# Start-up sequence reordered, with batch 0's query rows built on chip instead of through DRAM

A Trainium2 kernel in raw Bass, reviewed for correctness before it was run.

## The reference

~~~python
import numpy as np
import jax
import jax.numpy as jnp
def _softmax(x, axis=-1):
    return jax.nn.softmax(x, axis=axis)
def _gelu(x):
    return jax.nn.gelu(x, approximate=True)
def _silu(x):
    return jax.nn.silu(x)
def _sigmoid(x):
    return jax.nn.sigmoid(x)
def _layernorm(x, axis=-1, eps=1e-05):
    m = jnp.mean(x, axis=axis, keepdims=True)
    v = jnp.var(x, axis=axis, keepdims=True)
    return (x - m) / jnp.sqrt(v + eps)
def _scatter_add(tgt, idx, src, axis=0):
    return tgt.at[idx].add(src)
def _segment_sum(src, seg, n):
    return jax.ops.segment_sum(src, seg, n)
kernel_name = 'mk_flamingo_gated_d1_seqx_r8_65a035'
def setup_inputs(seed: int=0):
    np.random.seed(seed)
    _w = jnp.asarray
    def _rec_inputs():
        import jax
        import jax.numpy as jnp
        _rk = jax.random.key(seed)
        x = -0.0002928 + 1 * jax.random.normal(jax.random.fold_in(_rk, 1), (4, 512, 128), jnp.float32)
        _lenS = 512 - jax.random.randint(jax.random.fold_in(_rk, 7), (4,), 0, max(1, 512 // 4) + 1, jnp.int32)
        _lenS2 = 77 - jax.random.randint(jax.random.fold_in(_rk, 8), (4,), 0, max(1, 77 // 4) + 1, jnp.int32)
        _ctx_1024P = jax.random.normal(jax.random.fold_in(_rk, 11), (4, 16, 128), jnp.float32)
        _ctx_1024c = jax.random.dirichlet(jax.random.fold_in(_rk, 511), 0.3 * jnp.ones((16,), jnp.float32), (4, 77))
        _ctx_1024t = jnp.einsum('bsk,bkd->bsd', _ctx_1024c, _ctx_1024P)
        _ctx_1024t = _ctx_1024t * jax.lax.rsqrt(jnp.mean(jnp.square(_ctx_1024t)) + 1e-12) * 0.953939
        ctx_1024 = 4.13588e-05 + 0.999923 * (_ctx_1024t + 0.3 * jax.random.normal(jax.random.fold_in(_rk, 611), (4, 77, 128), jnp.float32))
        _g = jax.random.normal(jax.random.fold_in(_rk, 9001), (2, 1), jnp.float32)
        _g = jnp.sign(_g) * jnp.maximum(jnp.abs(_g), 1.0) + (_g == 0) * 1.0
        g_xattn = _g[0]
        g_ffn = _g[1]
        return (x, ctx_1024, g_xattn, g_ffn)
    x, ctx_1024, g_xattn, g_ffn = _rec_inputs()
    def _L0_xattn_setup():
        import jax, jax.numpy as jnp
        import numpy as np
        HIDDEN = 128
        NUM_HEADS = 16
        HEAD_DIM = HIDDEN // NUM_HEADS
        key = jax.random.key(seed)
        k1, k2, k3, k4, k5, k6 = jax.random.split(key, 6)
        B, SQ, SKV = (4, 128, 256)
        s = HIDDEN ** (-0.5)
        return {'xq': jax.random.normal(k1, (B, SQ, HIDDEN), jnp.float32), 'xkv': jax.random.normal(k2, (B, SKV, HIDDEN), jnp.float32), 'Wq': jax.random.normal(k3, (HIDDEN, HIDDEN), jnp.float32) * s, 'Wkv': jax.random.normal(k4, (2 * HIDDEN, HIDDEN), jnp.float32) * s, 'Wout': jax.random.normal(k5, (HIDDEN, HIDDEN), jnp.float32) * s, 'bout': jax.random.normal(k6, (HIDDEN,), jnp.float32) * 0.01}
    _L0_xattn_all = _L0_xattn_setup()
    _L0_xattn_in = {k: v for k, v in _L0_xattn_all.items() if k in ('Wq', 'Wkv', 'Wout', 'bout')}
    del _L0_xattn_all
    def _L0_ffn_setup():
        import jax, jax.numpy as jnp
        import numpy as np
        D_MODEL, D_FF, N_EXPERTS, TOP_K = (128, 512, 8, 2)
        key = jax.random.key(seed)
        k0, k1, k2, k3 = jax.random.split(key, 4)
        x = jax.random.normal(k0, (2, 256, D_MODEL), dtype=jnp.float32)
        Wg = jax.random.normal(k1, (D_MODEL, N_EXPERTS), dtype=jnp.float32) * 0.02
        W1 = jax.random.normal(k2, (N_EXPERTS, D_MODEL, D_FF), dtype=jnp.float32) * 0.02
        b1 = jnp.zeros((N_EXPERTS, D_FF), dtype=jnp.float32)
        W2 = jax.random.normal(k3, (N_EXPERTS, D_FF, D_MODEL), dtype=jnp.float32) * 0.02
        b2 = jnp.zeros((N_EXPERTS, D_MODEL), dtype=jnp.float32)
        return {'x': x, 'Wg': Wg, 'W1': W1, 'b1': b1, 'W2': W2, 'b2': b2}
    _L0_ffn_all = _L0_ffn_setup()
    _L0_ffn_in = {k: v for k, v in _L0_ffn_all.items() if k in ('Wg', 'W1', 'b1', 'W2', 'b2')}
    del _L0_ffn_all
    return {'x': x, 'ctx_1024': ctx_1024, 'g_xattn': g_xattn, 'g_ffn': g_ffn, 'L0_xattn_Wq': _L0_xattn_in['Wq'], 'L0_xattn_Wkv': _L0_xattn_in['Wkv'], 'L0_xattn_Wout': _L0_xattn_in['Wout'], 'L0_xattn_bout': _L0_xattn_in['bout'], 'L0_ffn_Wg': _L0_ffn_in['Wg'], 'L0_ffn_W1': _L0_ffn_in['W1'], 'L0_ffn_b1': _L0_ffn_in['b1'], 'L0_ffn_W2': _L0_ffn_in['W2'], 'L0_ffn_b2': _L0_ffn_in['b2']}
def reference(x, ctx_1024, g_xattn, g_ffn, L0_xattn_Wq, L0_xattn_Wkv, L0_xattn_Wout, L0_xattn_bout, L0_ffn_Wg, L0_ffn_W1, L0_ffn_b1, L0_ffn_W2, L0_ffn_b2):
    import jax
    import jax.numpy as jnp
    def _L0_xattn_ref(xq, xkv, Wq, Wkv, Wout, bout):
        import jax, jax.numpy as jnp
        import numpy as np
        HIDDEN = 128
        NUM_HEADS = 16
        HEAD_DIM = HIDDEN // NUM_HEADS
        B, SQ, H = xq.shape
        SKV = xkv.shape[1]
        scale = HEAD_DIM ** (-0.5)
        q = (xq @ Wq.T).reshape(B, SQ, NUM_HEADS, HEAD_DIM)
        kv = (xkv @ Wkv.T).reshape(B, SKV, 2, NUM_HEADS, HEAD_DIM)
        k, v = (kv[:, :, 0], kv[:, :, 1])
        att = jax.nn.softmax(jnp.einsum('bxhd,byhd->bhxy', q, k) * scale, axis=-1)
        x = jnp.einsum('bhxy,byhd->bxhd', att, v).reshape(B, SQ, H)
        return x @ Wout.T + bout
    def _L0_ffn_ref(x, Wg, W1, b1, W2, b2):
        import jax, jax.numpy as jnp
        import numpy as np
        D_MODEL, D_FF, N_EXPERTS, TOP_K = (128, 512, 8, 2)
        B = x.shape[:-1]
        xs = x.reshape(-1, x.shape[-1])
        T = xs.shape[0]
        gate_logits = xs @ Wg
        weights, sel = jax.lax.top_k(gate_logits, TOP_K)
        weights = jax.nn.softmax(weights.astype(jnp.float32), axis=1).astype(x.dtype)
        h = jax.nn.relu(jnp.einsum('td,edf->etf', xs, W1) + b1[:, None, :])
        out_e = jnp.einsum('etf,efd->etd', h, W2) + b2[:, None, :]
        tok = jnp.arange(T)
        picked = out_e[sel, tok[:, None]]
        out = jnp.einsum('tk,tkd->td', weights, picked)
        return out.reshape(*B, x.shape[-1])
    x = x + jnp.tanh(g_xattn[0]) * _L0_xattn_ref(_layernorm(x, axis=-1), ctx_1024, L0_xattn_Wq, L0_xattn_Wkv, L0_xattn_Wout, L0_xattn_bout)
    x = x + jnp.tanh(g_ffn[0]) * _L0_ffn_ref(_layernorm(x, axis=-1), L0_ffn_Wg, L0_ffn_W1, L0_ffn_b1, L0_ffn_W2, L0_ffn_b2)
    return x
_drawn_inputs = setup_inputs
def setup_inputs(seed=0):
    import zlib
    import numpy as np
    out = dict(_drawn_inputs(seed))
    spreads = {'L0_ffn_b1': (0.0, 0.435), 'L0_ffn_b2': (0.0, 0.1)}
    factors = {'L0_xattn_bout': 5.188}
    for name, (base, spread) in spreads.items():
        noise = np.random.default_rng([zlib.crc32(name.encode()), seed]).standard_normal(out[name].shape)
        drawn = base * np.exp(spread * noise) if base else spread * noise
        out[name] = jnp.asarray(drawn.astype(out[name].dtype))
    for name, factor in factors.items():
        out[name] = (out[name] * factor).astype(out[name].dtype)
    return out
~~~

## The kernel before

This version passed the check below.

Parts that the change does not touch are left out, as marked.

~~~python
from contextlib import ExitStack
import numpy as np
import concourse.bass as bass
from concourse import mybir
P = 128
B, S, D = 4, 512, 128
KEYS, HEADS, HD = 77, 16, 8
T = S // P
TILES = B * T
GRP = 4
GROUPS = HEADS // GRP
QD = GRP * HD
UNITS = HEADS // (2 * GRP)
HK = HEADS * KEYS
CH = -(-HK // P)
CROWS = [min(P, HK - P * c) for c in range(CH)]
H0 = [P * c // KEYS for c in range(CH)]
CHEADS = 3
VW = HD + 1
NMIN = 64
PTG = [range(0, 4), range(4, 8), range(8, CH)]
E, F, KF = 8, 512, 4
TOK = B * S
REG = TOK + P
PADROW = E * REG
ROWW = D + 1
NOWHERE = 1 << 20
NT = (2 * TOK + E * (P - 1)) // P
PARCELS = [(T * b, T) for b in range(B - 1)] + [(TILES - T, T // 2), (TILES - T // 2, T // 2)]
R = 6
U = 3
_names = [("ident", P), ("upper", P), ("ones", P), ("kmask", GRP), ("klow", 1), ("vmask", CH * CHEADS), ("ebase", E),
          ("expert", E), ("le", E * E), ("tile", NT * E), ("tile128", NT)]
CC, _o = {}, 0
for _n, _w in _names:
    CC[_n] = (_o, _o + _w)
    _o += _w
CW = _o
def constants():
    c = np.zeros((P, CW), np.float32)
    put = lambda n, a: c.__setitem__((slice(None), slice(*CC[n])), np.asarray(a, np.float32).reshape(-1, CC[n][1] - CC[n][0]))
    p = np.arange(P)
    put("ident", np.eye(P))
    put("upper", p[:, None] < p[None, :])
    put("ones", np.ones((P, P)))
    put("kmask", p[:, None] % QD // HD == np.arange(GRP))
    put("klow", np.where(p[:, None] >= P // 2, -1, 0))
    head = (P * np.arange(CH)[None, :, None] + p[:, None, None]) // KEYS
    want = np.array(H0)[None, :, None] + np.arange(CHEADS)
    put("vmask", (head == want) & (head < HEADS))
    put("ebase", np.tile(REG * np.arange(E), (P, 1)))
    put("expert", np.tile(np.arange(E), (P, 1)))
    put("le", np.tile((np.arange(E)[None, :] <= np.arange(E)[:, None]).reshape(-1), (P, 1)))
    put("tile", np.tile(np.repeat(np.arange(NT), E), (P, 1)))
    put("tile128", np.tile(P * np.arange(NT), (P, 1)))
    ids = 2 * (P * np.arange(TILES)[None, :, None] + p[:, None, None]) + np.arange(2)
    i = np.concatenate([ids.reshape(P, -1), np.zeros((P, D)), np.full((P, 1), NOWHERE)], 1)
    return c, i.astype(np.int32)
def flamingo(nc, x, ctx, g_x, g_f, wq, wkv, wout, bout, wg, w1, b1, w2, b2, cf, ci, out):
    f32, f32r, bf16, i32 = mybir.dt.float32, mybir.dt.float32r, mybir.dt.bfloat16, mybir.dt.int32
    ALU, ACT, AX = mybir.AluOpType, mybir.ActivationFunctionType, mybir.AxisListType.X
    ds = bass.ds
    PE, DVE = mybir.EngineType.PE, mybir.EngineType.DVE
    st = ExitStack()
    with st:
        sb = lambda n, s, d=f32: st.enter_context(nc.sbuf_tensor(n, s, d))
        pb = lambda n, s, d=f32: st.enter_context(nc.psum_tensor(n, s, d))
        sem = lambda n: st.enter_context(nc.semaphore(n))
        rows_dram = nc.dram_tensor("rows_by_expert", [PADROW + P, ROWW], f32, kind="Internal").ap()
        q_dram = nc.dram_tensor("q_parts_dram", [B, 2, P, S], f32, kind="Internal").ap()
        y_dram = nc.dram_tensor("expert_results", [2 * TOK, D], f32, kind="Internal").ap()
        cst = sb("cst", [P, CW])
        cint = sb("cint", [P, 2 * TILES + ROWW], i32)
        C = lambda n: cst[:, CC[n][0]:CC[n][1]]
# ... lines 75 to 85 left out
        b1_in = sb("b1_in", [E * KF, P])
        w2_sb = sb("w2_sb", [P, E, KF, D])
        b2_bc = sb("b2_bc", [P, E, D])
        x_sb = sb("x_sb", [P, TILES, D])
        xb = sb("xb", [P, TILES, D])
        x1 = sb("x1", [P, TILES, D])
        ctx_sb = sb("ctx_sb", [KEYS, B, D])
        ctxT = sb("ctxT", [P, B, 3, KEYS])
        wk_rep = sb("wk_rep", [P, GROUPS, 4, QD])
        k_high = sb("k_high", [P, GROUPS * KEYS], f32r)
        k_rows = sb("k_rows", [P, GROUPS * KEYS], f32r)
        kblk = sb("kblk", [P, B, HK], f32r)
        q_parts = sb("q_parts", [P, 2, S], f32r)
        q_rows = sb("q_rows", [P, 2, GROUPS, S], f32r)
        vblk = sb("vblk", [P, B, CH, NMIN])
        stat1, mv1, rs1 = sb("stat1", [P, T, 6]), sb("mv1", [P, TILES, 2]), sb("rs1", [P, TILES])
        stat2, mv2, rs2 = sb("stat2", [P, T, 6]), sb("mv2", [P, TILES, 2]), sb("rs2", [P, TILES])
        half1, half2 = sb("half1", [P, TILES]), sb("half2", [P, TILES])
        guess = sb("guess", [P, 2, T])
        newton = sb("newton", [P, T])
        xn = sb("xn", [P, T, D])
        xnT = sb("xnT", [P, S])
        smax = sb("smax", [P, 2, HEADS])
        dif = sb("dif", [P, 2, HK])
# ... lines 110 to 146 left out
        acc, res = xb, x_sb
        sc_ps = pb("sc_ps", [P, 4, 512])
        pt_ps = pb("pt_ps", [P, 2, 512])
        o_ps = pb("o_ps", [P, 512])
        m_ps = pb("m_ps", [P, 512])
        up_ps = sc_ps[:, 0:U, :]
        xt_ps, y_ps = pt_ps[:, 0, 0:P], pt_ps[:, 1, 0:D]
        ld_id, ld_c, ld_w, ld_g, ld_wg, ld_e = (sem(n) for n in ("ld_id", "ld_c", "ld_w", "ld_g", "ld_wg", "ld_e"))
        ld_b1 = sem("ld_b1")
        w1_ready = sem("w1_ready")
        wout_done = sem("wout_done")
        counts_done = sem("counts_done")
        ld_x = [sem(f"ld_x{b}") for b in range(B)]
        ld_ctx = sem("ld_ctx")
        q_high = sem("q_high")
        k_hi = sem("k_hi")
        q_out = sem("q_out")
        q_in = [sem("q_in0"), sem("q_in1")]
        root1, root2 = sem("root1"), sem("root2")
        seed1, seed2 = sem("seed1"), sem("seed2")
        set_p = sem("set_p")
        tanh_done = sem("tanh_done")
        d = sem("d")
        xn_done = sem("xn_done")
        xs_done = sem("xs_done")
        id_done = sem("id_done")
        m_full = sem("m_full")
        m_read = sem("m_read")
        k_done = sem("k_done")
        xb_done = sem("xb_done")
# ... lines 177 to 206 left out
        def tile(i, c):
            return i * R + c, c % U, c % R, i + c // R
        def freed(g):
            return g - 1 if g < B else B - 2
        def at_parcel(g):
            n, k = PARCELS[g]
            return slice(n % T, n % T + k), slice(n, n + k)
        def sent(g):
            return scat[g % 2], 16 * 2 * sum(PARCELS[h][1] for h in range(g % 2, g + 1, 2))
        PREP = ["xn", "q", "ctx", "b1", "k", "v"]
        AHEAD = {(0, 0): [("stats1", 2)], (0, 1): [("xn", 1)], (0, 2): [("q", 1)], (1, 1): [("k", 1)], (2, 1): [("v", 1)], (2, 2): [("norm1", 2)]}
        BEHIND = {(0, 0): ["attn"], (1, 2): ["out"], (2, 1): ["norm2"], (2, 2): ["xs"], (3, 0): ["logit"], (3, 1): ["route"],
                  (3, 2): ["rank"]}
        g = B - 1
        LAST = {(0, 0): [("attn", g - 1)], (0, 1): [("out", g - 1)], (1, 1): [("norm2", g - 1)], (1, 2): [("xs", g - 1)],
                (2, 0): [("logit", g - 1)], (2, 1): [("route", g - 1), ("attn", g)], (2, 2): [("rank", g - 1), ("out", g)],
                (3, 0): [("norm2", g)], (3, 2): [("xs", g)]}
        FINISH = [("attn", g + 1), ("out", g + 1), ("logit", g), ("norm2", g + 1), ("route", g), ("xs", g + 1), ("logit", g + 1),
                  ("rank", g), ("route", g + 1), ("rank", g + 1)]
        def slot_steps(n, k):
            b, t = divmod(n, T)
            if b == B - 1:
                return LAST.get((t, k), [])
            return ([(s, b + at) for s, at in AHEAD.get((t, k), []) if b + at < B] +
                    ([(s, b - 1) for s in BEHIND.get((t, k), [])] if b else []))
        order = [("w", 0)] + [(s, 0) for s in PREP]
        for n in range(TILES):
            for k in range(3):
                order += slot_steps(n, k)
        order += FINISH
        M = {s: i + 1 for i, s in enumerate(s for s in order + [("count", 0)] if s[0] not in ("stats1", "norm1", "norm2", "route"))}
        def tail(queue, e):
            row = queue.value_load(tbi[0:1, 2, e:e + 1], min_val=REG * e, max_val=REG * e + TOK)
            queue.dma_start(rows_dram[ds(row, P), :], cint[:, 2 * TILES:].bitcast(f32)).then_inc(padded, 16)
        @block.sync
        def _(sp):
            sp.dma_start(x_sb[:, 0:T, :], x[0].rearrange("(t p) d -> p t d", p=P)).then_inc(ld_x[0], 16)
            sp.dma_start(ident, cf[:, 0:P]).then_inc(ld_id, 16)
            sp.dma_start(cst[:, P:], cf[:, P:]).then_inc(ld_c, 16)
            sp.dma_start(ctx_sb[:], ctx.rearrange("b k d -> k b d")).then_inc(ld_ctx, 16)
            sp.dma_start(wg_sb[:, 0:E], wg).then_inc(ld_wg, 16)
            sp.dma_start(b1_in[:], b1.rearrange("e (k p) -> (e k) p", k=KF)).then_inc(ld_b1, 16)
            for b in range(1, B):
                sp.dma_start(x_sb[:, T * b:T * b + T, :], x[b].rearrange("(t p) d -> p t d", p=P)).then_inc(ld_x[b], 16)
            def spread_q(b):
                sp.wait_ge(m_read, M["q", b])
                sp.dma_start(q_dram[b].rearrange("h p s -> p h s"), q_parts[:].bitcast(f32)).then_inc(q_out, 16)
                sp.wait_ge(q_out, 16 * (b + 1))
                if b >= 2:
                    sp.wait_ge(sc_full, UNITS * T * (b - 1))
                for k in range(4):
                    sp.dma_start(q_rows[QD * k:QD * k + QD, b % 2, :, :].bitcast(f32),
                                 q_dram[b, k % 2].rearrange("(g r) s -> r g s", r=QD)).then_inc(q_in[b % 2], 16)
            spread_q(0)
            sp.dma_start(w1_sb[:, :, 0:F], w1.rearrange("e d f -> d e f")).then_inc(ld_e, 16)
            for k in range(KF):
                sp.dma_start(w2_sb[:, :, k, :], w2[:, k * P:k * P + P, :].rearrange("e f d -> f e d")).then_inc(ld_e, 16)
            sp.dma_start(b2_bc[:].rearrange("p e d -> p (e d)"), b2.rearrange("e f -> (e f)").rearrange("(o n) -> o n", o=1).to_broadcast([P, E * D])).then_inc(ld_e, 16)
            for b in range(1, B):
                spread_q(b)
            pad = cint[:, 2 * TILES:].bitcast(f32)
            sp.wait_ge(ld_c, 32)
            sp.dma_start(rows_dram[PADROW:PADROW + P, :], pad).then_inc(padded, 16)
# ... lines 270 to 300 left out
        def _(pe):
            def use(step):
                if M[step] > 1:
                    pe.wait_ge(m_read, M[step] - 1)
            def misc(name, b):
                if name in ("stats1", "norm1", "norm2", "route"):
                    return
                if name == "rank":
                    pe.wait_ge(cast_done, b + 1)
                    use((name, b))
                    lo, n = PARCELS[b][0] % T, PARCELS[b][1]
                    rk = m_ps[:, 0:n * E]
                    pe.matmul(rk, upper_b[:], ohb[:, lo:lo + n, :].rearrange("p t e -> p (t e)"), start=True, stop=False, skip_group_check=True)
                    for k in range(1, n):
                        pe.matmul(rk[:, k * E:], ones_b[:], ohb[:, lo:lo + n - k, :].rearrange("p t e -> p (t e)"),
                                  start=False, stop=False, skip_group_check=True)
                    for k in range(n):
                        mm = pe.matmul(rk[:, k * E:k * E + E], ones_b[:], carryb[:], start=False, stop=k == n - 1, skip_group_check=True)
                    mm.then_inc(m_full, 1)
                    return
                use((name, b))
                if name == "ctx":
                    pe.wait_ge(ld_ctx, 16)
                    for k in range(B):
                        mm = pe.transpose(m_ps[:, k * KEYS:k * KEYS + KEYS], ctx_sb[:, k, :], ident[0:KEYS, 0:KEYS])
                elif name == "b1":
                    pe.wait_ge(ld_b1, 16)
                    mm = pe.transpose(m_ps[:, 0:E * KF], b1_in[:], ident[0:E * KF, 0:E * KF])
                elif name == "k":
                    for g in range(GROUPS):
                        mm = pe.matmul(m_ps[:, g * KEYS:g * KEYS + KEYS], wk_rep[:, g, :, :].rearrange("p a b -> p (a b)"),
                                       ctxT[:, b, 0, :], start=True, stop=True, skip_group_check=True)
                elif name == "v":
                    if b == 0:
                        pe.wait_ge(set_p, 3)
                    for c in range(CH):
                        o = P * c % KEYS
                        mm = pe.matmul(m_ps[0:P, c * CHEADS * HD:c * CHEADS * HD + NMIN], ctxT[:, b, :, :].rearrange("p r k -> p (r k)")[:, o:o + P],
                                       wvT[:, H0[c] * HD:H0[c] * HD + NMIN], start=True, stop=True, skip_group_check=True)
                elif name in ("xn", "attn", "xs"):
                    if name == "attn":
                        pe.wait_ge(o_read, sum(PARCELS[b]))
                    else:
                        pe.wait_ge(xn_done if name == "xn" else xs_done, b + 1)
                    src = {"xn": xn, "attn": attn, "xs": xs}[name]
                    ts = slice(0, T) if name == "xn" else at_parcel(b)[0]
# ... lines 347 to 350 left out
                elif name == "out":
# ... lines 352 to 354 left out
                    for t in range(ts.start, ts.stop):
                        mm = pe.matmul(m_ps[:, t * P:t * P + P], attnT[:, t * P:t * P + P], wT[:, D:], start=True, stop=True, skip_group_check=True)
                elif name == "logit":
                    if b == 0:
                        pe.wait_ge(ld_wg, 16)
                    ts = at_parcel(b)[0]
                    for t in range(ts.start, ts.stop):
                        mm = pe.matmul(m_ps[:, t * NMIN:t * NMIN + NMIN], xsT[:, t * P:t * P + P], wg_sb[:], start=True, stop=True, skip_group_check=True)
                mm.then_inc(m_full, 1)
            def scores(n):
                b, t = divmod(n, T)
                if t == 0:
                    pe.wait_ge(q_in[b % 2], 16 * 4 * (b // 2 + 1))
                    pe.wait_ge(k_done, b + 1)
                for u in range(UNITS):
                    i = n * UNITS + u
                    if i >= 2:
                        pe.wait_ge(sc_read, i - 1)
                    for g in range(2):
                        h = (2 * u + g) * GRP * KEYS
                        mm = pe.matmul(sc_ps[:, 2 * (i % 2) + g, 0:GRP * KEYS], q_rows[:, b % 2, 2 * u + g, t * P:t * P + P],
                                       kblk[:, b, h:h + GRP * KEYS], start=True, stop=True)
                    mm.then_inc(sc_full, 1)
            def turn_probs(n):
                pe.wait_ge(pr_done, n + 1)
                for g, cs in enumerate(PTG):
# ... lines 381 to 383 left out
                    for k, c in enumerate(cs):
                        mm = pe.transpose(pt_ps[0:CROWS[c], i % 2, k * P:k * P + P], prob[:, n % 2, c * P:c * P + CROWS[c]], ident)
                    mm.then_inc(pt_full, 1)
            def values(n):
                b, t = divmod(n, T)
                if n >= 1:
                    pe.wait_ge(o_read, n)
                if t == 0:
                    pe.wait_ge(m_read, M["v", b])
                for g, cs in enumerate(PTG):
                    pe.wait_ge(pt_read, n * len(PTG) + g + 1)
                    for c in cs:
                        mm = pe.matmul(o_ps[:, H0[c] * VW:H0[c] * VW + NMIN], pT[0:CROWS[c], n % 2, c * P:c * P + P],
                                       vblk[0:CROWS[c], b, c, :],
                                       start=c == 0, stop=c == CH - 1, skip_group_check=True)
                mm.then_inc(pv_done, 1)
            pe.wait_ge(ld_id, 16)
            pe.wait_ge(ld_w, 48)
            for k in range(4):
                mm = pe.transpose(m_ps[:, k * D:k * D + D], w_in[:, k, :], ident)
            mm.then_inc(m_full, 1)
            for name in PREP:
                misc(name, 0)
            scores(0)
            def slot_of(n, k):
                for step in slot_steps(n, k):
                    misc(*step)
            for n in range(TILES):
                if n + 1 < TILES:
                    scores(n + 1)
                slot_of(n, 0)
                turn_probs(n)
# ... lines 416 to 421 left out
            pe.wait_ge(cast_done, len(PARCELS) + 1)
            pe.matmul(m_ps[:, 0:E], ones_b[:], carryb[:], start=True, stop=True).then_inc(m_full, 1)
            def x_turn(i, c):
                j, u, r, w = tile(i, c)
                pe.wait_ge(x_tile[r], 16 * (w + 1))
                if c:
                    pe.wait_ge(xt_read, j)
                pe.transpose(xt_ps, xg[:, r, 0:D], ident).then_inc(xt_full, 1)
            def up(i, c):
                j, u, r, w = tile(i, c)
# ... lines 432 to 435 left out
                for k in range(KF):
                    mm = pe.matmul(up_ps[:, u, k * P:k * P + P], w1_now[:, u, k * P:k * P + P], xgT[:, u, :],
                                   start=True, stop=True, skip_group_check=True)
                mm.then_inc(up_full, 1)
            def down(i, c, ex):
                j, u, r, w = tile(i, c)
# ... lines 442 to 444 left out
                for k in range(KF):
                    mm = pe.matmul(y_ps, hT[:, u, k * P:k * P + P], w2_sb[:, ds(ex, 1), k, :], start=k == 0, stop=k == KF - 1)
                mm.then_inc(dn_full, 1)
            def step(i, c, ex, turn=True):
                if turn:
                    x_turn(i, c + 1)
# ... lines 451 to 470 left out
        @block.scalar
        def _(act):
            act.dma_start(w_in[:, 0, :], wq).then_inc(ld_w, 16)
            act.dma_start(w_in[:, 1:3, :], wkv.rearrange("(k o) i -> o k i", k=2)).then_inc(ld_w, 16)
            act.dma_start(w_in[:, 3, :], wout).then_inc(ld_w, 16)
            act.dma_start(cint[:], ci).then_inc(ld_c, 16)
            act.dma_start(gates[:, 0:1], g_x.rearrange("(o n) -> o n", o=1).to_broadcast([P, 1])).then_inc(ld_g, 16)
            act.dma_start(gates[:, 1:2], g_f.rearrange("(o n) -> o n", o=1).to_broadcast([P, 1])).then_inc(ld_g, 16)
            act.dma_start(bo[:], bout.rearrange("(o n) -> o n", o=1).to_broadcast([P, D])).then_inc(ld_g, 16)
            act.wait_ge(ld_g, 48)
            act.activation(tg[:], gates[:], ACT.Tanh).then_inc(tanh_done, 1)
            def misc(name, b):
                if name not in ("ctx", "b1", "k", "q", "xn", "attn", "xs", "logit"):
                    return
                act.wait_ge(m_full, M[name, b])
                if name == "k":
                    if b:
                        act.wait_ge(m_read, M["k", b - 1])
                    act.activation(k_high[:], m_ps[:, 0:GROUPS * KEYS], ACT.Copy).then_inc(k_hi, 1)
                elif name == "q":
                    if b:
                        act.wait_ge(q_out, 16 * b)
                    act.activation(q_parts[:, 0, :], m_ps[:], ACT.Copy).then_inc(q_high, 1)
                elif name == "ctx":
                    for k in range(3):
                        a = act.activation(ctxT[:, :, k, :], m_ps[:, 0:B * KEYS].rearrange("p (b k) -> p b k", k=KEYS), ACT.Copy)
                    a.then_inc(m_read, 1)
                elif name == "b1":
                    act.activation(w1_sb[:, :, F:], m_ps[:, 0:E * KF].rearrange("p (e k) -> p e k", k=KF), ACT.Copy).then_inc(m_read, 1)
                elif name == "logit":
                    if b:
                        act.wait_ge(slots_done, freed(b) + 1)
                    ts = at_parcel(b)[0]
                    act.activation(lg[:, ts, :], m_ps[:, 0:T * NMIN].rearrange("p (t n) -> p t n", n=NMIN)[:, ts, 0:E], ACT.Copy).then_inc(m_read, 1)
                else:
                    dst = {"xn": xnT, "attn": attnT, "xs": xsT}[name]
                    ts = slice(0, T) if name == "xn" else at_parcel(b)[0]
                    w = slice(ts.start * P, ts.stop * P)
                    act.activation(dst[:, w], m_ps[:, w], ACT.Copy).then_inc(m_read, 1)
            def exps(n):
                act.wait_ge(sc_read, UNITS * (n + 1))
# ... lines 512 to 514 left out
            def evac(n):
                if n >= 2:
                    act.wait_ge(pv_done, n - 1)
                for g, cs in enumerate(PTG):
                    i = n * len(PTG) + g
                    act.wait_ge(pt_full, i + 1)
                    full = [c for c in cs if CROWS[c] == P]
                    w = len(full) * P
                    o = cs[0] * P
                    a = act.activation(pT[:, n % 2, o:o + w], pt_ps[:, i % 2, 0:w], ACT.Copy)
                    if len(full) < len(cs):
                        r = CROWS[-1]
                        a = act.activation(pT[0:r, n % 2, o + w:o + w + P], pt_ps[0:r, i % 2, w:w + P], ACT.Copy)
                    a.then_inc(pt_read, 1)
            for name in PREP:
                misc(name, 0)
            exps(0)
            def slot_of(n, k):
                for step in slot_steps(n, k):
                    misc(*step)
            for n in range(TILES):
                slot_of(n, 0)
                evac(n)
                slot_of(n, 1)
                if n + 1 < TILES:
                    exps(n + 1)
                slot_of(n, 2)
            for step in FINISH:
                misc(*step)
            act.wait_ge(counts_done, 1)
            for e in range(1, E, 2):
                tail(act, e)
            act.activation(wts[:, 0, :], gap[:], ACT.Exp).then_inc(exp_w, 1)
            def x_copy(i, c):
                j, u, r, w = tile(i, c)
                act.wait_ge(xt_full, j + 1)
                if c >= U:
                    act.wait_ge(up_full, j - U + 1)
                act.activation(xgT[:, u, :], xt_ps, ACT.Copy).then_inc(xt_read, 1)
            def relu(i, c):
                j, u, r, w = tile(i, c)
# ... lines 556 to 576 left out
        def _(dve):
# ... lines 578 to 582 left out
            def read_m(ins):
                ins.then_inc(m_read, 1)
            def stats(n, src, stat, mv, half, rs, seeded):
                for t in range(n):
# ... lines 587 to 594 left out
                do(dve.tensor_single_scalar(a.bitcast(i32), v.bitcast(i32), 1, ALU.logical_shift_right))
                dve.tensor_scalar(rs.bitcast(i32), a.bitcast(i32), -1.0, float(0x5F3759DF), ALU.mult, ALU.add).then_inc(seeded, 1)
            def roots(n, half, y):
                v = guess[:, 0, 0:n]
# ... lines 599 to 607 left out
            def bt(a, b):
                return a[:, T * b:T * b + T]
            def stats1(b):
                dve.wait_ge(ld_x[b], 16)
                if b:
                    dve.wait_ge(seed1, b)
                stats(T, bt(x_sb, b), stat1, bt(mv1, b), bt(half1, b), bt(rs1, b), seed1)
            def misc(name, b):
                if name == "stats1":
                    stats1(b)
                elif name == "norm1":
                    dve.wait_ge(root1, b + 1)
                    if b:
                        dve.wait_ge(m_full, M["xn", b - 1])
                    normalised(T, xn, bt(x_sb, b), bt(mv1, b), bt(rs1, b), xn_done)
                elif name == "k":
                    dve.wait_ge(k_hi, b + 1)
                    if b:
                        dve.wait_ge(k_done, b)
                    dve.scalar_tensor_tensor(k_rows[:], k_high[:].bitcast(f32), C("klow"), m_ps[:, 0:GROUPS * KEYS],
                                             ALU.mult, ALU.add).then_inc(m_read, 1)
                elif name == "q":
                    dve.wait_ge(q_high, b + 1)
                    dve.tensor_tensor(q_parts[:, 1, :], m_ps[:], q_parts[:, 0, :].bitcast(f32), ALU.subtract).then_inc(m_read, 1)
                elif name == "v":
                    dve.wait_ge(m_full, M[name, b])
                    v = vblk[:, b, :, 0:CHEADS * VW].rearrange("p c (h w) -> p c h w", w=VW)
                    read_m(dve.tensor_tensor(v[:, :, :, 0:HD], m_ps[:, 0:CH * CHEADS * HD].rearrange("p (c h w) -> p c h w", h=CHEADS, w=HD),
                                             C("vmask").rearrange("p (c h) -> p c h", c=CH).unsqueeze(3).to_broadcast([P, CH, CHEADS, HD]), ALU.mult))
                elif name == "out":
# ... lines 638 to 641 left out
                    dve.tensor_tensor(x1[:, al, :].rearrange("p t d -> p (t d)"), m_ps[:, w],
                                      xb[:, al, :].rearrange("p t d -> p (t d)"), ALU.add).then_inc(m_read, 1)
                    dve.wait_ge(m_read, M[name, b])
                    if b:
                        dve.wait_ge(seed2, b)
                    stats(PARCELS[b][1], x1[:, al, :], stat2, mv2[:, al, :], half2[:, al], rs2[:, al], seed2)
                elif name == "norm2":
# ... lines 649 to 654 left out
                    if b:
                        dve.wait_ge(m_full, M["xs", freed(b)])
                        dve.wait_ge(rows_done, freed(b) + 1)
                    normalised(PARCELS[b][1], xs[:, ts, :], x1[:, al, :], mv2[:, al, :], rs2[:, al], xs_done)
                elif name == "route":
                    ts, al = at_parcel(b)
                    n = PARCELS[b][1]
                    dve.wait_ge(m_read, M["logit", b])
                    for t in range(ts.start, ts.stop):
                        last = dve.max(top[:, t, :], lg[:, t, :])
# ... lines 665 to 681 left out
                elif name == "rank":
# ... lines 683 to 685 left out
                    dve.tensor_tensor(pos[:, ts, :], m_ps[:, 0:n * E].rearrange("p (t e) -> p t e", e=E),
                                      C("ebase").unsqueeze(1).to_broadcast([P, n, E]), ALU.add).then_inc(m_read, 1)
                    dve.wait_ge(m_read, M[name, b])
                    for k in range(2):
                        last = dve.tensor_tensor(posk[:, k, ts, :], oh[:, k, ts, :], pos[:, ts, :], ALU.mult)
# ... lines 691 to 694 left out
                    dve.tensor_copy(slot[:, :, ts], slotf[:, :, ts]).then_inc(slots_done, 1)
            def softmax(n):
                for u in range(UNITS):
                    i = n * UNITS + u
# ... lines 699 to 704 left out
                    o = dif[:, n % 2, u * 2 * GRP * KEYS:(u + 1) * 2 * GRP * KEYS].rearrange("p (g h k) -> p g h k", g=2, k=KEYS)
                    dve.tensor_tensor(o, s, m.unsqueeze(3).to_broadcast([P, 2, GRP, KEYS]), ALU.subtract).then_inc(sc_read, 1)
            def normalise(n):
                b, t = divmod(n, T)
                dve.wait_ge(pv_done, n + 1)
                if t == 0 and b:
                    dve.wait_ge(m_full, M["attn", b - 1])
                ov = o_ps[:, 0:HEADS * VW].rearrange("p (h w) -> p h w", w=VW)
                do(dve.reciprocal(rsum[:], ov[:, :, HD]))
                dve.tensor_tensor(attn[:, t, :].rearrange("p (h w) -> p h w", w=HD), ov[:, :, 0:HD],
                                  rsum[:].unsqueeze(2).to_broadcast([P, HEADS, HD]), ALU.mult).then_inc(o_read, 1)
            do(dve.memset(carry[:], 0.0))
            stats1(0)
            dve.wait_ge(m_full, 1)
            dve.tensor_scalar(wT[:, 0:D], m_ps[:, 0:D], float(HD) ** -0.5, None, ALU.mult)
            dve.tensor_copy(wk_rep[:], m_ps[:, D:2 * D].rearrange("p (g r) -> p g r", g=GROUPS).unsqueeze(2).to_broadcast([P, GROUPS, 4, QD]))
            dve.tensor_copy(wvT[:, 0:D], m_ps[:, 2 * D:3 * D])
            read_m(dve.tensor_copy(wT[:, D:], m_ps[:, 3 * D:]))
            misc("norm1", 0)
            stats1(1)
            misc("q", 0)
            dve.wait_ge(ld_c, 32)
            misc("k", 0)
            dve.wait_ge(set_p, 3)
            for b in range(B):
                last = dve.tensor_copy(vblk[:, b, :, 0:CHEADS * VW].rearrange("p c (h w) -> p c h w", w=VW)[:, :, :, HD],
                                       C("vmask").rearrange("p (c h) -> p c h", c=CH))
            do(last)
            misc("v", 0)
            misc("norm1", 1)
            dve.tensor_copy(upper_b[:], C("upper"))
            do(dve.tensor_copy(ones_b[:], C("ones")))
            softmax(0)
            def slot_of(n, k):
                for step in slot_steps(n, k):
                    misc(*step)
            for n in range(TILES):
                slot_of(n, 0)
                if n + 1 < TILES:
                    softmax(n + 1)
                slot_of(n, 1)
                normalise(n)
                slot_of(n, 2)
            for step in FINISH:
                misc(*step)
            dve.tensor_copy(carryb[:], carry[:]).then_inc(cast_done, 1)
            dve.wait_ge(m_full, M["count", 0])
            cnt = m_ps[:, 0:E]
            dve.tensor_tensor(tbi[:, 2, :], cnt, C("ebase"), ALU.add).then_inc(counts_done, 1)
            do(dve.tensor_scalar(tbi[:, 0, :], cnt, float(P - 1), None, ALU.add))
            do(dve.tensor_single_scalar(tbi[:, 1, :], tbi[:, 0, :], 7, ALU.logical_shift_right))
# ... lines 756 to 767 left out
            dve.tensor_scalar(first_row[:], tj[:, 3, :], float(PADROW), None, ALU.min)
            dve.tensor_scalar(tile_expert[:], tj[:, 0, :], float(E - 1), None, ALU.min).then_inc(tab_done, 1)
            dve.wait_ge(exp_w, 1)
            do(dve.tensor_scalar(wts[:, 1, :], wts[:, 0, :], 1.0, None, ALU.add))
            do(dve.reciprocal(wts[:, 1, :], wts[:, 1, :]))
            do(dve.tensor_scalar(wts[:, 2, :], wts[:, 1, :], tg[:, 1:2], None, ALU.mult))
            dve.tensor_tensor(wts[:, 3, :], wts[:, 0, :], wts[:, 2, :], ALU.mult).then_inc(wts_done, 1)
            dve.wait_ge(tab_done, 1)
            dve.wait_ge(ld_e, 16 * (2 + KF))
# ... lines 777 to 781 left out
            def result(i, c, ex):
                j, u, r, w = tile(i, c)
                dve.wait_ge(dn_full, j + 1)
                if c >= R:
                    dve.wait_ge(y_out[r], 16 * w)
                dve.tensor_tensor(yt[:, r, :].unsqueeze(1), y_ps.unsqueeze(1), b2_bc[:, ds(ex, 1), :], ALU.add).then_inc(y_done, 1)
            def step(i, c, ex, ahead):
                weights(i, c + 2, ahead)
# ... lines 790 to 816 left out
        def _(pool):
# ... lines 818 to 825 left out
            def k_block(b):
                pool.wait_ge(m_read, M["k", b])
                pool.tensor_tensor(kblk[:, b, :].rearrange("p (g h k) -> p g h k", g=GROUPS, k=KEYS),
                                   k_rows[:].bitcast(f32).rearrange("p (g k) -> p g k", g=GROUPS).unsqueeze(2).to_broadcast([P, GROUPS, GRP, KEYS]),
                                   C("kmask").unsqueeze(1).unsqueeze(3).to_broadcast([P, GROUPS, GRP, KEYS]), ALU.mult).then_inc(k_done, 1)
            def newton_root(b, seeded, half, rs, rooted):
                pool.wait_ge(seeded, b + 1)
# ... lines 833 to 842 left out
            def with_bias(b):
                pool.wait_ge(ld_x[b], 16)
                pool.tensor_tensor(xb[:, T * b:T * b + T, :], x_sb[:, T * b:T * b + T, :],
                                   tbo[:].unsqueeze(1).to_broadcast([P, T, D]), ALU.add).then_inc(xb_done, 1)
            def prepare(g):
                ts, al = at_parcel(g)
# ... lines 849 to 867 left out
            k_block(0)
            pool.wait_ge(tanh_done, 1)
            done(pool.tensor_scalar(tbo[:], bo[:], tg[:, 0:1], None, ALU.mult))
            pool.wait_ge(m_read, M["w", 0])
            pool.tensor_scalar(wT[:, D:], wT[:, D:], tg[:, 0:1], None, ALU.mult).then_inc(wout_done, 1)
            for b in range(B):
                with_bias(b)
# ... lines 875 to 893 left out
            def ids(i, c):
# ... lines 895 to 898 left out
                at = xg[:, r, D:ROWW].bitcast(i32)
                pool.tensor_tensor(dest[:, r:r + 1], at, cint[:, 2 * TILES:2 * TILES + 1], ALU.add).then_inc(id_done, 1)
            def y_send(i, c):
                j, u, r, w = tile(i, c)
# ... lines 903 to 906 left out
                pool.indirect_dma_start(out=y_dram, out_offset=bass.IndirectOffsetOnAxis(ap=dest[:, r:r + 1], axis=0),
                                        in_=yt[:, r, :], in_offset=None, bounds_check=bound, oob_is_err=False).then_inc(y_out[r], 16)
            last, bound = pool.alloc_register("last_result"), pool.alloc_register("bound")
            pool.reg_mov(last, 2 * TOK - 2)
# ... lines 911 to 923 left out
_INS = ["x", "ctx_1024", "g_xattn", "g_ffn", "L0_xattn_Wq", "L0_xattn_Wkv", "L0_xattn_Wout", "L0_xattn_bout",
        "L0_ffn_Wg", "L0_ffn_W1", "L0_ffn_b1", "L0_ffn_W2", "L0_ffn_b2"]
_OUTS = [((B, S, D), "float32")]
def kernel(**inputs):
# ... lines 928 to 934 left out
    for name, a in given + list(zip(("constants", "integers"), constants())):
        arrays[f"in_{name}_dram"] = a
        args.append(nc.dram_tensor(f"in_{name}_dram", a.shape, _mybir.dt.from_np(a.dtype), kind="ExternalInput").ap())
    for i, (shape, dtype) in enumerate(_OUTS):
        dt = _mybir.dt.from_np(_np.dtype(dtype))
        args.append(nc.dram_tensor(f"out_{i}_dram", shape, dt, kind="ExternalOutput").ap())
# ... lines 941 to 944 left out
~~~

## The change

The change shortens the path to the first score matmul. Batch 0's queries no longer travel through `q_dram`. A replicated weight `wq_rep` lets four matmuls write each head group's query, repeated over four row blocks, straight into the four idle `sc_ps` banks, and ACT and DVE split it into high and low parts in `q_rows`. The context and `xn` transposes use the idle `pt_ps` banks, so they no longer queue for `m_ps`. The tanh and `norm1(1)` steps move behind the work that the first scores need, and `stats1(1)` moves behind the `wq_rep` copy and `misc("k", 0)`.

~~~diff
--- before.py
+++ after.py
@@ -28,9 +28,9 @@
 NT = (2 * TOK + E * (P - 1)) // P
 PARCELS = [(T * b, T) for b in range(B - 1)] + [(TILES - T, T // 2), (TILES - T // 2, T // 2)]
 R = 6
 U = 3
-_names = [("ident", P), ("upper", P), ("ones", P), ("kmask", GRP), ("klow", 1), ("vmask", CH * CHEADS), ("ebase", E),
+_names = [("ident", P), ("upper", P), ("ones", P), ("kmask", GRP), ("klow", 1), ("qlow", 1), ("vmask", CH * CHEADS), ("ebase", E),
           ("expert", E), ("le", E * E), ("tile", NT * E), ("tile128", NT)]
 CC, _o = {}, 0
 for _n, _w in _names:
     CC[_n] = (_o, _o + _w)
@@ -43,8 +43,9 @@
     put("ident", np.eye(P))
     put("upper", p[:, None] < p[None, :])
     put("ones", np.ones((P, P)))
     put("kmask", p[:, None] % QD // HD == np.arange(GRP))
+    put("qlow", np.where(p[:, None] // QD % 2, -1, 0))
     put("klow", np.where(p[:, None] >= P // 2, -1, 0))
     head = (P * np.arange(CH)[None, :, None] + p[:, None, None]) // KEYS
     want = np.array(H0)[None, :, None] + np.arange(CHEADS)
     put("vmask", (head == want) & (head < HEADS))
@@ -91,8 +92,9 @@
         x1 = sb("x1", [P, TILES, D])
         ctx_sb = sb("ctx_sb", [KEYS, B, D])
         ctxT = sb("ctxT", [P, B, 3, KEYS])
         wk_rep = sb("wk_rep", [P, GROUPS, 4, QD])
+        wq_rep = sb("wq_rep", [P, GROUPS, 4, QD])
         k_high = sb("k_high", [P, GROUPS * KEYS], f32r)
         k_rows = sb("k_rows", [P, GROUPS * KEYS], f32r)
         kblk = sb("kblk", [P, B, HK], f32r)
         q_parts = sb("q_parts", [P, 2, S], f32r)
@@ -157,8 +159,12 @@
         wout_done = sem("wout_done")
         counts_done = sem("counts_done")
         ld_x = [sem(f"ld_x{b}") for b in range(B)]
         ld_ctx = sem("ld_ctx")
+        f_full = sem("f_full")
+        f_copy = sem("f_copy")
+        wq_done = sem("wq_done")
+        f_rows = sem("f_rows")
         q_high = sem("q_high")
         k_hi = sem("k_hi")
         q_out = sem("q_out")
         q_in = [sem("q_in0"), sem("q_in1")]
@@ -212,10 +218,9 @@
             n, k = PARCELS[g]
             return slice(n % T, n % T + k), slice(n, n + k)
         def sent(g):
             return scat[g % 2], 16 * 2 * sum(PARCELS[h][1] for h in range(g % 2, g + 1, 2))
-        PREP = ["xn", "q", "ctx", "b1", "k", "v"]
-        AHEAD = {(0, 0): [("stats1", 2)], (0, 1): [("xn", 1)], (0, 2): [("q", 1)], (1, 1): [("k", 1)], (2, 1): [("v", 1)], (2, 2): [("norm1", 2)]}
+        AHEAD = {(0, 1): [("xn", 1), ("stats1", 2)], (0, 2): [("q", 1)], (1, 1): [("k", 1)], (2, 1): [("v", 1)], (2, 2): [("norm1", 2)]}
         BEHIND = {(0, 0): ["attn"], (1, 2): ["out"], (2, 1): ["norm2"], (2, 2): ["xs"], (3, 0): ["logit"], (3, 1): ["route"],
                   (3, 2): ["rank"]}
         g = B - 1
         LAST = {(0, 0): [("attn", g - 1)], (0, 1): [("out", g - 1)], (1, 1): [("norm2", g - 1)], (1, 2): [("xs", g - 1)],
@@ -228,9 +233,9 @@
             if b == B - 1:
                 return LAST.get((t, k), [])
             return ([(s, b + at) for s, at in AHEAD.get((t, k), []) if b + at < B] +
                     ([(s, b - 1) for s in BEHIND.get((t, k), [])] if b else []))
-        order = [("w", 0)] + [(s, 0) for s in PREP]
+        order = [("w", 0), ("k", 0), ("b1", 0), ("v", 0)]
         for n in range(TILES):
             for k in range(3):
                 order += slot_steps(n, k)
         order += FINISH
@@ -250,15 +255,14 @@
                 sp.dma_start(x_sb[:, T * b:T * b + T, :], x[b].rearrange("(t p) d -> p t d", p=P)).then_inc(ld_x[b], 16)
             def spread_q(b):
                 sp.wait_ge(m_read, M["q", b])
                 sp.dma_start(q_dram[b].rearrange("h p s -> p h s"), q_parts[:].bitcast(f32)).then_inc(q_out, 16)
-                sp.wait_ge(q_out, 16 * (b + 1))
+                sp.wait_ge(q_out, 16 * b)
                 if b >= 2:
                     sp.wait_ge(sc_full, UNITS * T * (b - 1))
                 for k in range(4):
                     sp.dma_start(q_rows[QD * k:QD * k + QD, b % 2, :, :].bitcast(f32),
                                  q_dram[b, k % 2].rearrange("(g r) s -> r g s", r=QD)).then_inc(q_in[b % 2], 16)
-            spread_q(0)
             sp.dma_start(w1_sb[:, :, 0:F], w1.rearrange("e d f -> d e f")).then_inc(ld_e, 16)
             for k in range(KF):
                 sp.dma_start(w2_sb[:, :, k, :], w2[:, k * P:k * P + P, :].rearrange("e f d -> f e d")).then_inc(ld_e, 16)
             sp.dma_start(b2_bc[:].rearrange("p e d -> p (e d)"), b2.rearrange("e f -> (e f)").rearrange("(o n) -> o n", o=1).to_broadcast([P, E * D])).then_inc(ld_e, 16)
@@ -318,13 +322,9 @@
                         mm = pe.matmul(rk[:, k * E:k * E + E], ones_b[:], carryb[:], start=False, stop=k == n - 1, skip_group_check=True)
                     mm.then_inc(m_full, 1)
                     return
                 use((name, b))
-                if name == "ctx":
-                    pe.wait_ge(ld_ctx, 16)
-                    for k in range(B):
-                        mm = pe.transpose(m_ps[:, k * KEYS:k * KEYS + KEYS], ctx_sb[:, k, :], ident[0:KEYS, 0:KEYS])
-                elif name == "b1":
+                if name == "b1":
                     pe.wait_ge(ld_b1, 16)
                     mm = pe.transpose(m_ps[:, 0:E * KF], b1_in[:], ident[0:E * KF, 0:E * KF])
                 elif name == "k":
                     for g in range(GROUPS):
@@ -362,10 +362,13 @@
                         mm = pe.matmul(m_ps[:, t * NMIN:t * NMIN + NMIN], xsT[:, t * P:t * P + P], wg_sb[:], start=True, stop=True, skip_group_check=True)
                 mm.then_inc(m_full, 1)
             def scores(n):
                 b, t = divmod(n, T)
+                if n == 0:
+                    pe.wait_ge(f_rows, GROUPS)
+                elif t == 0:
+                    pe.wait_ge(q_in[b % 2], 16 * 4 * ((b + 1) // 2))
                 if t == 0:
-                    pe.wait_ge(q_in[b % 2], 16 * 4 * (b // 2 + 1))
                     pe.wait_ge(k_done, b + 1)
                 for u in range(UNITS):
                     i = n * UNITS + u
                     if i >= 2:
@@ -401,10 +404,25 @@
             pe.wait_ge(ld_w, 48)
             for k in range(4):
                 mm = pe.transpose(m_ps[:, k * D:k * D + D], w_in[:, k, :], ident)
             mm.then_inc(m_full, 1)
-            for name in PREP:
-                misc(name, 0)
+            pe.wait_ge(ld_ctx, 16)
+            for k in range(B):
+                mm = pe.transpose(pt_ps[:, 0, k * KEYS:k * KEYS + KEYS], ctx_sb[:, k, :], ident[0:KEYS, 0:KEYS])
+            mm.then_inc(f_full, 1)
+            pe.wait_ge(f_copy, 1)
+            misc("k", 0)
+            pe.wait_ge(xn_done, 1)
+            for t in range(T):
+                mm = pe.transpose(pt_ps[:, 1, t * P:t * P + P], xn[:, t, :], ident)
+            mm.then_inc(f_full, 1)
+            pe.wait_ge(f_copy, 2)
+            pe.wait_ge(wq_done, 1)
+            for g in range(GROUPS):
+                pe.matmul(sc_ps[:, g, :], wq_rep[:, g, :, :].rearrange("p a b -> p (a b)"), xnT[:],
+                          start=True, stop=True).then_inc(f_full, 1)
+            misc("b1", 0)
+            misc("v", 0)
             scores(0)
             def slot_of(n, k):
                 for step in slot_steps(n, k):
                     misc(*step)
@@ -476,26 +494,22 @@
             act.dma_start(cint[:], ci).then_inc(ld_c, 16)
             act.dma_start(gates[:, 0:1], g_x.rearrange("(o n) -> o n", o=1).to_broadcast([P, 1])).then_inc(ld_g, 16)
             act.dma_start(gates[:, 1:2], g_f.rearrange("(o n) -> o n", o=1).to_broadcast([P, 1])).then_inc(ld_g, 16)
             act.dma_start(bo[:], bout.rearrange("(o n) -> o n", o=1).to_broadcast([P, D])).then_inc(ld_g, 16)
-            act.wait_ge(ld_g, 48)
-            act.activation(tg[:], gates[:], ACT.Tanh).then_inc(tanh_done, 1)
             def misc(name, b):
-                if name not in ("ctx", "b1", "k", "q", "xn", "attn", "xs", "logit"):
+                if name not in ("b1", "k", "q", "xn", "attn", "xs", "logit"):
                     return
                 act.wait_ge(m_full, M[name, b])
                 if name == "k":
                     if b:
                         act.wait_ge(m_read, M["k", b - 1])
                     act.activation(k_high[:], m_ps[:, 0:GROUPS * KEYS], ACT.Copy).then_inc(k_hi, 1)
                 elif name == "q":
-                    if b:
-                        act.wait_ge(q_out, 16 * b)
+                    if b == 1:
+                        act.wait_ge(f_rows, GROUPS)
+                    else:
+                        act.wait_ge(q_out, 16 * (b - 1))
                     act.activation(q_parts[:, 0, :], m_ps[:], ACT.Copy).then_inc(q_high, 1)
-                elif name == "ctx":
-                    for k in range(3):
-                        a = act.activation(ctxT[:, :, k, :], m_ps[:, 0:B * KEYS].rearrange("p (b k) -> p b k", k=KEYS), ACT.Copy)
-                    a.then_inc(m_read, 1)
                 elif name == "b1":
                     act.activation(w1_sb[:, :, F:], m_ps[:, 0:E * KF].rearrange("p (e k) -> p e k", k=KF), ACT.Copy).then_inc(m_read, 1)
                 elif name == "logit":
                     if b:
@@ -525,10 +539,23 @@
                     if len(full) < len(cs):
                         r = CROWS[-1]
                         a = act.activation(pT[0:r, n % 2, o + w:o + w + P], pt_ps[0:r, i % 2, w:w + P], ACT.Copy)
                     a.then_inc(pt_read, 1)
-            for name in PREP:
-                misc(name, 0)
+            act.wait_ge(f_full, 1)
+            for k in range(3):
+                a = act.activation(ctxT[:, :, k, :], pt_ps[:, 0, 0:B * KEYS].rearrange("p (b k) -> p b k", k=KEYS), ACT.Copy)
+            a.then_inc(f_copy, 1)
+            misc("k", 0)
+            act.wait_ge(f_full, 2)
+            act.activation(xnT[:], pt_ps[:, 1, :], ACT.Copy).then_inc(f_copy, 1)
+            for g in range(GROUPS):
+                act.wait_ge(f_full, 3 + g)
+                if g >= 2:
+                    act.wait_ge(f_rows, g - 1)
+                act.activation(q_parts[:, g % 2, :], sc_ps[:, g, :], ACT.Copy).then_inc(f_copy, 1)
+            act.wait_ge(ld_g, 48)
+            act.activation(tg[:], gates[:], ACT.Tanh).then_inc(tanh_done, 1)
+            misc("b1", 0)
             exps(0)
             def slot_of(n, k):
                 for step in slot_steps(n, k):
                     misc(*step)
@@ -616,9 +643,11 @@
                 if name == "stats1":
                     stats1(b)
                 elif name == "norm1":
                     dve.wait_ge(root1, b + 1)
-                    if b:
+                    if b == 1:
+                        dve.wait_ge(f_full, 2)
+                    elif b:
                         dve.wait_ge(m_full, M["xn", b - 1])
                     normalised(T, xn, bt(x_sb, b), bt(mv1, b), bt(rs1, b), xn_done)
                 elif name == "k":
                     dve.wait_ge(k_hi, b + 1)
@@ -716,26 +745,32 @@
             do(dve.memset(carry[:], 0.0))
             stats1(0)
             dve.wait_ge(m_full, 1)
             dve.tensor_scalar(wT[:, 0:D], m_ps[:, 0:D], float(HD) ** -0.5, None, ALU.mult)
-            dve.tensor_copy(wk_rep[:], m_ps[:, D:2 * D].rearrange("p (g r) -> p g r", g=GROUPS).unsqueeze(2).to_broadcast([P, GROUPS, 4, QD]))
+            spread = lambda w: w.rearrange("p (g r) -> p g r", g=GROUPS).unsqueeze(2).to_broadcast([P, GROUPS, 4, QD])
+            dve.tensor_copy(wk_rep[:], spread(m_ps[:, D:2 * D]))
             dve.tensor_copy(wvT[:, 0:D], m_ps[:, 2 * D:3 * D])
             read_m(dve.tensor_copy(wT[:, D:], m_ps[:, 3 * D:]))
             misc("norm1", 0)
-            stats1(1)
-            misc("q", 0)
+            dve.wait_ge(m_read, M["w", 0])
+            dve.tensor_copy(wq_rep[:], spread(wT[:, 0:D])).then_inc(wq_done, 1)
             dve.wait_ge(ld_c, 32)
             misc("k", 0)
+            stats1(1)
+            for g in range(GROUPS):
+                dve.wait_ge(f_copy, 3 + g)
+                dve.scalar_tensor_tensor(q_rows[:, 0, g, :], q_parts[:, g % 2, :].bitcast(f32), C("qlow"), sc_ps[:, g, :],
+                                         ALU.mult, ALU.add).then_inc(f_rows, 1)
             dve.wait_ge(set_p, 3)
             for b in range(B):
                 last = dve.tensor_copy(vblk[:, b, :, 0:CHEADS * VW].rearrange("p c (h w) -> p c h w", w=VW)[:, :, :, HD],
                                        C("vmask").rearrange("p (c h) -> p c h", c=CH))
             do(last)
             misc("v", 0)
+            softmax(0)
             misc("norm1", 1)
             dve.tensor_copy(upper_b[:], C("upper"))
             do(dve.tensor_copy(ones_b[:], C("ones")))
-            softmax(0)
             def slot_of(n, k):
                 for step in slot_steps(n, k):
                     misc(*step)
             for n in range(TILES):
~~~

## The check

The check is the build for the chip, then a run in the instruction-level simulator with its race detector on. The run must end, and the outputs must be finite and agree with the reference within bounds. The ways it can end:

A. it passes
B. a data race: two accesses to the same memory (SBUF, PSUM or DRAM) that nothing orders, a PSUM bank conflict among them
C. a semaphore race: a wait that different increments can meet, or an increment or clear that is not ordered with a wait and can change what the wait sees
D. deadlock or hang: instructions wait on each other for ever, whether the build finds the cycle, the simulator stops, or the run times out
E. NaN or inf turns up in an output or on the way
F. wrong values: finite, but they differ from the reference by more than the check allows
G. a read of memory that was never written or still holds another tile's data, or an access out of bounds
H. the build refuses the kernel: no space, an operand or instruction that the hardware rules do not allow, or a check of the builder such as low-precision accumulation
I. the chip stops the program with an error

## The review, before the run

**New start-up buffers**
- `pt_ps` bank 0: PE writes the context transposes and raises `f_full` to 1. ACT copies to `ctxT` and raises `f_copy` to 1, and PE waits for that before `misc("k", 0)`. Safe.
- `pt_ps` bank 1: PE waits `xn_done` 1, `f_full` goes to 2, ACT copies to `xnT`, and `f_copy` goes to 2. PE waits for it, so `turn_probs(0)` finds both banks free. Safe.
- `sc_ps` banks 0 to 3: each matmul raises `f_full` to 3..6. ACT waits `3 + g`. DVE waits `f_copy` `3 + g`, so ACT and DVE never read one bank together. `scores(0)` waits `f_rows` 4 before overwriting. Safe.
- `q_parts[:, g % 2, :]`: ACT reuses a half only after `f_rows` reaches `g - 1`. Batch 1's use waits `f_rows` 4. Safe.
- `xn` is rewritten by `norm1(1)` after `f_full` 2. `xnT` is rewritten only after ACT has passed `f_full` 6. Safe.
- `wT[:, 0:D]` to `wq_rep`: DVE waits `m_read` 1 first, and Pool scales only `wT[:, D:]`. Safe.

**Layout and numerics**
- `wq_rep[:, g, a, r]` is `wT[:, 32g + r]`, the row order of the old `(g r)` DMA.
- `qlow` is 0 on even 32-row blocks and -1 on odd ones. They receive high and low parts as the old `k % 2` did.
- One PSUM tensor input per DVE instruction, as in the `klow` form that already passed.
- `wq_rep` costs 2 KiB per partition. The visible tensors leave room.

**`m_full` and `m_read` numbering**
`order` now gives w=1, k=2, b1=3, v=4, then ("xn",1)=5 and ("q",1)=6. PE, ACT and DVE each run their parts of k, b1 and v in a compatible order. No visible use of `M["ctx",0]`, `M["q",0]` or `M["xn",0]` is left.

**DMA counts**
`spread_q` now starts at b=1, and `q_out` is waited at 16·b. `q_in[1]` reaches 64 then 128, and `q_in[0]` reaches 64. The new formula `16 * 4 * ((b + 1) // 2)` gives 64, 64, 128 for b=1, 2, 3. Slot 0 of `q_rows` is refilled for b=2 after `sc_full` 8, which ends batch 0's scores. Correct.

**`q_high`: least trust**
ACT raises this semaphore only in `misc("q", b)`: `act.activation(q_parts[:, 0, :], m_ps[:], ACT.Copy).then_inc(q_high, 1)`. Before the change, `PREP` ran it for b=0, so after batch b the count was b+1. Now `("q", 0)` is never run. The replacement copies raise `f_copy` instead.

The DVE side is untouched: `dve.wait_ge(q_high, b + 1)`. The other counts that lost batch 0 were rebased (`q_out`, `q_in`, and `norm1`'s wait on `xn`). This one was not. `k_hi` and `xn_done` keep their batch-0 increments, so their b+1 waits still hold.

Traced at slot (0, 2) of tile 0:
- PE issues the q matmul for b=1, and `m_full` becomes 6.
- ACT passes `f_rows` 4, copies, and `q_high` becomes 1.
- DVE waits for `q_high` 2.
- The next increment is ACT's `misc("q", 2)`, which needs `m_full` to reach `M["q", 2]`.
- PE's `use` holds every later `m_ps` step until `m_read` reaches 6. That increment belongs to the DVE subtraction that is stuck.

SP also stops, in `spread_q(1)` on `m_read` 6. ACT and Pool then run out of produced work. The cycle is closed, and no visible line raises `q_high` elsewhere. The hunk offsets around that DVE branch agree (+27, then +29 after two added lines), so no hidden edit lies there.

Everything before this point appears ordered, so a race report or a build refusal ahead of the hang is unlikely.

Chances: A 2%, B 3%, C 1%, D 90%, E 0.5%, F 1%, G 0.5%, H 2%, I 0%.

Forecast: D

## The result

The version deadlocked.

~~~text
DeadlockException: Deadlock detected!
simulate(): machine quiescent with 35 timeline(s) still parked — deadlock:
  core 0 I-1733: parked on SemWait { wait: SyncWait { sync_type: semaphore, id: 134, ant_name: Some("m_full"), wait_mode: sem_ge_imm, wait_value: Some(7), wait_reg: None }, receive_overhead_ns: 4 }
  core 0 I-2273: parked on SemWait { wait: SyncWait { sync_type: semaphore, id: 119, ant_name: Some("q_high"), wait_mode: sem_ge_imm, wait_value: Some(2), wait_reg: None }, receive_overhead_ns: 7 }
  core 0 I-2275: parked on DeviceAcquire { device: Engine { engine: DVE, component: WAIT_STAGE }, role: OTHER, parts: DeviceParts { mask: 65535, mode: 0 } }
  core 0 I-2277: parked on DeviceAcquire { device: Engine { engine: DVE, component: WAIT_STAGE }, role: OTHER, parts: DeviceParts { mask: 65535, mode: 0 } }
  core 0 I-3322: parked on SemWait { wait: SyncWait { sync_type: semaphore, id: 135, ant_name: Some("m_read"), wait_mode: sem_ge_imm, wait_value: Some(7), wait_reg: None }, receive_overhead_ns: 35 }
  core 0 I-3324: parked on DeviceAcquire { device: Engine { engine: Pool, component: WAIT_STAGE }, role: OTHER, parts: DeviceParts { mask: 65535, mode: 0 } }
  core 0 I-3326: parked on DeviceAcquire { device: Engine { engine: Pool, component: WAIT_STAGE }, role: OTHER, parts: DeviceParts { mask: 65535, mode: 0 } }
  core 0 I-3328: parked on DeviceAcquire { device: Engine { engine: Pool, component: WAIT_STAGE }, role: OTHER, parts: DeviceParts { mask: 65535, mode: 0 } }
  core 0 I-3330: parked on DeviceAcquire { device: Engine { engine: Pool, component: WAIT_STAGE }, role: OTHER, parts: DeviceParts { mask: 65535, mode: 0 } }
  core 0 I-3332: parked on DeviceAcquire { device: Engine { engine: Pool, component: WAIT_STAGE }, role: OTHER, parts: DeviceParts { mask: 65535, mode: 0 } }
  core 0 I-3334: parked on DeviceAcquire { device: Engine { engine: Pool, component: WAIT_STAGE }, role: OTHER, parts: DeviceParts { mask: 65535, mode: 0 } }
  core 0 I-3336: parked on DeviceAcquire { device: Engine { engine: Pool, component: WAIT_STAGE }, role: OTHER, parts: DeviceParts { mask: 65535, mode: 0 } }
  core 0 I-3338: parked on DeviceAcquire { device: Engine { engine: Pool, component: WAIT_STAGE }, role: OTHER, parts: DeviceParts { mask: 65535, mode: 0 } }
  core 0 I-3346: parked on DeviceAcquire { device: Engine { engine: Pool, component: ISSUE_QUEUE }, role: OTHER, parts: DeviceParts { mask: 65535, mode: 0 } }
  core 0 I-567: parked on DeviceAcquire { device: Engine { engine: PE, component:
~~~

## The repair

A later version passed the same check. Against the failing version:

~~~diff
--- before.py
+++ after.py
@@ -650,19 +650,19 @@
                         dve.wait_ge(m_full, M["xn", b - 1])
                     normalised(T, xn, bt(x_sb, b), bt(mv1, b), bt(rs1, b), xn_done)
                 elif name == "k":
                     dve.wait_ge(k_hi, b + 1)
                     if b:
                         dve.wait_ge(k_done, b)
                     dve.scalar_tensor_tensor(k_rows[:], k_high[:].bitcast(f32), C("klow"), m_ps[:, 0:GROUPS * KEYS],
                                              ALU.mult, ALU.add).then_inc(m_read, 1)
                 elif name == "q":
-                    dve.wait_ge(q_high, b + 1)
+                    dve.wait_ge(q_high, b)
                     dve.tensor_tensor(q_parts[:, 1, :], m_ps[:], q_parts[:, 0, :].bitcast(f32), ALU.subtract).then_inc(m_read, 1)
                 elif name == "v":
                     dve.wait_ge(m_full, M[name, b])
                     v = vblk[:, b, :, 0:CHEADS * VW].rearrange("p c (h w) -> p c h w", w=VW)
                     read_m(dve.tensor_tensor(v[:, :, :, 0:HD], m_ps[:, 0:CH * CHEADS * HD].rearrange("p (c h w) -> p c h w", h=CHEADS, w=HD),
                                              C("vmask").rearrange("p (c h) -> p c h", c=CH).unsqueeze(3).to_broadcast([P, CH, CHEADS, HD]), ALU.mult))
                 elif name == "out":
                     ts, al = at_parcel(b)
                     w = slice(ts.start * P, ts.stop * P)
~~~

## Why

**The fault.** The change removes one increment of `q_high` and keeps the count that its waiter expects.

In the old code `PREP` held `"q"`, so `misc("q", 0)` ran on ACT, and DVE called `misc("q", 0)` in a line of its own. ACT ended that step with `act.activation(q_parts[:, 0, :], m_ps[:], ACT.Copy).then_inc(q_high, 1)`. After batch b the semaphore stood at b + 1, and `dve.wait_ge(q_high, b + 1)` was right.

The new start-up builds batch 0's query rows through `f_full`, `f_copy` and `f_rows`. Its copies into `q_parts[:, g % 2, :]` raise `f_copy`, and `("q", 0)` is never run. The first `q` step is now batch 1, after which `q_high` is 1. The DVE wait was not edited, so it asks for 2.

**The numbers.** `order` gives w=1, k=2, b1=3, v=4. `AHEAD` then adds `("xn", 1)` as 5 in slot (0, 1), `("q", 1)` as 6 in slot (0, 2), and `("k", 1)` as 7 in slot (1, 1).

**The order of events.**
- In slot 2 of tile 0, PE posts `m_full` 6. ACT copies and raises `q_high` to 1. DVE reaches its own `misc("q", 1)` and waits for 2. This is I-2273 in the message, since no other printed line waits on `q_high`.
- ACT goes on to slot 1 of tile 1, where `misc("k", 1)` waits for `m_full` 7. This is I-1733.
- PE would post that 7 in its own `misc("k", 1)`. There `use` first waits for `m_read` 6, and the sixth `m_read` is the DVE subtraction that stands directly behind the parked wait.
- The second `q_high` increment is in ACT's `misc("q", 2)`. By `AHEAD` that falls in slot 2 of tile 4, after the step at which ACT is parked.
- I-3322 waits for `m_read` 7, which is the value that `k_block(1)` waits for; the lines with its call are left out, but the Pool instructions parked behind it fit. That increment is DVE's `k` step, also behind the parked wait.

So DVE waits for an ACT instruction that lies later in ACT's code. ACT waits for PE, and PE's next `m_ps` step waits for DVE.

**The repair.** Its single changed line is `dve.wait_ge(q_high, b)`. With batches 1, 2 and 3 the waits become 1, 2 and 3, and ACT's increments reach exactly those values.

This cures the fault and does not merely quiet the check. All printed `q_high` increments come from ACT's `misc("q", b)` copy, one per batch from batch 1 on. A count of b therefore means that batch b's copy into `q_parts[:, 0, :]` is complete, and DVE's read of it is still ordered. ACT's copy itself waited for `m_full`, so the `m_ps` read stays covered too. The later version passed the same check, so nothing else in the new start-up stood in the way.

**What is not settled.** The message is cut off at its PE line, and 35 timelines are parked, so the waits of PE and SP are not printed. PE's place is derived from `use` and `slot_steps`, with part of its tile loop left out. By its code SP would stop in `spread_q(1)` on `m_read` 6, but the printed part does not show it.

## On a chip

A chip would hang as well, because no instruction that can still run raises `q_high` to 2. This rests on the code and on the Trainium skill's page "Debugging Trainium Hangs", which names an unsatisfiable set of semaphore waits as a cause of kernel hangs; there the run would end as an execution timeout.

## The review in hindsight

The review was right and named the line. The deciding step was to list the semaphores that had lost their batch-0 increment and ask of each whether its waits had been rebased: "The other counts that lost batch 0 were rebased (`q_out`, `q_in`, and `norm1`'s wait on `xn`). This one was not."

It then traced slot (0, 2) with real counts, predicted the DVE wait for 2, and closed the cycle through PE's `use` and `m_read` 6. The tool's `q_high` value of 2 and ACT's `m_full` value of 7 fit that trace.

It also compared the hunk offsets around the DVE branch. Equal offsets show that no lines were added or lost there on balance; they would not show one line replaced by another. That the wait is unchanged follows from the diff having no hunk on it, and the repair's diff shows `b + 1` still standing. The other start-up buffers that it called safe are borne out by the one-line repair passing.

## What to carry to other kernels

When the first trip of a repeated step is replaced by a special path, list every semaphore which that step raised and count its increments again from zero. Then visit every wait on each of those semaphores, on every engine, including lines that the diff does not touch. Where the step raises the semaphore by one a trip and nothing else raises it, a wait of the form `b + 1` counts trip 0's increment; if trip 0 no longer runs the step, the wait has to be rebased to `b`, or the new path has to post the increment at a point that still means what the waiter relies on.
